# A change to a kernel

A Trainium2 kernel in raw Bass. Each change is traced through the code before it is run; then its result is given, and at the end why.

## The inputs

From the reference program:

~~~python
kernel_name = 'mk_gnn_resnorm_d1_gnn_r8_697fc6'
~~~

The reference program's inputs, by name, type and shape:

~~~text
x: float32 [6250, 256]
src: int32 [100000]
dst: int32 [100000]
L0_gnn_Wq: float32 [256, 256]
L0_gnn_bq: float32 [256]
L0_gnn_Wk: float32 [256, 256]
L0_gnn_bk: float32 [256]
L0_gnn_Wv: float32 [256, 256]
L0_gnn_bv: float32 [256]
L0_gnn_Wp: float32 [256, 256]
L0_gnn_bp: float32 [256]
L0_gnn_ln_g: float32 [256]
L0_gnn_ln_b: float32 [256]
L0_gnn_W1: float32 [1024, 256]
L0_gnn_b1: float32 [1024]
L0_gnn_W2: float32 [256, 1024]
L0_gnn_b2: float32 [256]
~~~

## The kernel

This version passes the check below. Parts that the changes do not touch are left out, as marked.

~~~python
import concourse.bass as bass
from concourse import mybir
from contextlib import ExitStack
P = 128
C, H = 256, 8
HD = C // H
HIDDEN = 4 * C
KC = C // P
FC = HIDDEN // P
ACC = C + H
KVW = 2 * C + H
TILES = 4
SLOTS = 8
HALF_TURN = SLOTS // 2
HALF = 16
WIN = 32
PAUSE = 64
WINDOW_STARTS = (0, 10, 25, 41)
PAIR_TILES = 2 * TILES
STORE_ROWS = 80
FIRST_OUT = WIN
CLIP = 10.0
SCALE = float(HD) ** -0.5
EPS = 1e-5
ROOT_SHARE = float(C) ** -0.5
ROOT_STEPS = 3 + 3 + 5 + 1
NORM_STEPS = 2 + ROOT_STEPS
ROOT_MAGIC = float(0x5F3759DF)
NO_NODE = 1 << 20
SB = 2 * P
# ... lines 31 to 36 left out
X_TILE = TILES - 1
X_FIRST = 3
X_ODD = 7
X_SLOT = 7
EX_COL = 0
IOTA_COL = 2 * TILES * H
GENERAL_STEPS = 15 + FC + 2 * NORM_STEPS
def configure(nodes, edges):
    global NODES, EDGES, BATCHES, PAIRS, TURNS, HALVES, EDGE_COLS, FULL_TILES, REST
# ... lines 46 to 48 left out
    HALVES = -(-edges // (P * HALF))
    BATCHES = HALVES * HALF // TILES
    PAIRS = BATCHES // 2
    TURNS = -(-(BATCHES + 3) // SLOTS)
# ... lines 53 to 57 left out
    X_TILES += [divmod(2 * p + 5, SLOTS) + (X_TILE,) for p in range(X_ODD)]
    X_TILES += [(turn, X_SLOT, X_TILE) for turn in range(TURNS) if x_turn(turn)]
    EDGE_COLS = BATCHES * TILES
    FULL_TILES, REST = divmod(edges, P)
# ... lines 62 to 66 left out
    SUPERBLOCKS = -(-nodes // SB)
    FIRST_ROWS = nodes - (SUPERBLOCKS - 1) * SB
# ... lines 69 to 73 left out
def x_turn(turn):
    return not isinstance(turn, int) or X_TURN <= turn < LOOP_FROM + 2 * LOOPED
def x_early(turn, i):
    p = 4 * turn + i // 2 if isinstance(turn, int) else X_ODD
    return X_FIRST + p if p < X_ODD else None
def x_tiles(turn, i):
    if not isinstance(turn, int):
        return (X_TILE,) if i == X_SLOT else ()
    return tuple(t for u, b, t in X_TILES if (u, b) == (turn, i))
def x_index(turn, i):
    if not isinstance(turn, int):
        return turn + (x_index(LOOP_FROM, i) - LOOP_FROM)
    return max(k for k, (u, b, t) in enumerate(X_TILES) if (u, b) == (turn, i))
def kv_done(turn, i):
    if isinstance(turn, int):
        return sum(16 * (TILES - len(x_tiles(u, i))) for u in range(turn + 1))
    each = 16 * (TILES - len(x_tiles(turn, i)))
    return turn * each + (kv_done(LOOP_FROM, i) - LOOP_FROM * each)
configure(6250, 100000)
def gnn_program(nc, xT, x, x_src, w_qkvT, b_kv, wpT, b_rows, ln_gb, w1T, b1, w2T, edge_src, edge_dst, edge_dstT,
# ... lines 94 to 97 left out
    q_dram = nc.dram_tensor("q_rows", [Q_UNITS * SB, 2 * C], f32r).ap()
# ... lines 99 to 101 left out
    with ctx:
        def sb(name, shape, dt=f32, stack=ctx):
            return stack.enter_context(nc.sbuf_tensor(name, shape, dt))
        def sem(name):
            return ctx.enter_context(nc.semaphore(name))
# ... lines 107 to 134 left out
        dst_rows = sb("dst_rows", [P, 2, HALF_TURN * P], i32)
        distance = sb("distance", [P, 2 * P])
        onehotT = sb("onehotT", [P, 4, 2 * P], f32r)
        idle_rows = sb("idle_rows", [P, 2, TILES, PAUSE])
        onehot = sb("onehot", [P, 4, PAIR_TILES, WIN])
        qwin = sb("qwin", [P, 4, 2, C], f32r)
# ... lines 141 to 147 left out
        den = sb("den", [P, 2, H])
        rden = sb("rden", [P, 2, H])
# ... lines 150 to 171 left out
        tile_start = sb("tile_start", [P, 2, TILES], f32, early)
# ... lines 173 to 178 left out
        kv = sb("kv", [P, SLOTS, TILES, KVW])
        prod = sb("prod", [P, 2, TILES * C])
        staged = sb("staged", [P, 2, ACC])
        clipped = sb("clipped", [P, 2, TILES * H])
        score = sb("score", [P, 2, TILES * H])
        quad = ctx.enter_context(nc.psum_tensor("quad", [P, 4, 512], f32))
        bank4 = ctx.enter_context(nc.psum_tensor("bank4", [P, 512], f32))
        bank5 = ctx.enter_context(nc.psum_tensor("bank5", [P, 512], f32))
# ... lines 187 to 224 left out
        s_qwin = [sem(f"q_window_in{t}") for t in range(4)]
        s_kv = [sem(f"kv_in{t}") for t in range(SLOTS)]
# ... lines 227 to 237 left out
        s_qe = sem("q_rows_ready")
        s_prod = sem("prod_ready")
        s_score = sem("score_ready")
        s_clip = sem("clipped_ready")
        s_exp = sem("exp_ready")
        s_ev = sem("weighted_ready")
# ... lines 244 to 303 left out
        def weight_part(t):
            return (slice(t, t + 1), slice(C, 3 * C)) if t < KC else (slice(0, KC), slice(0, C))
        early_x = [xq_sb[:], wvT[:].rearrange("p (k n) -> p k n", k=KC)]
        early_q = [q_next[:], qwin[:, 0:2]]
# ... lines 308 to 312 left out
        def exists(n, count):
            return 0 <= n < count if isinstance(n, int) else True
# ... lines 315 to 323 left out
        def gathered(n):
            if not isinstance(n, int) or n < SLOTS:
                return TILES
            return sum((n // 2 * PAIR_TILES + 2 * t + n % 2) * P < EDGES for t in range(TILES))
        def moments_done(turn):
            return turn + max(turn - 2, 0) if isinstance(turn, int) else 2 * turn - 2
        def pairs_needed(s):
            return min(4 * s + 3, PAIRS) if isinstance(s, int) else 4 * s + 3
# ... lines 332 to 359 left out
        def divide_sums():
            return nc.vector.tensor_tensor(wv[:].rearrange("p a (h d) -> p a h d", d=HD),
                                           agg_in[:, :, 0:C].rearrange("p a (h d) -> p a h d", d=HD),
                                           rden[:].unsqueeze(3).broadcast_to([P, 2, H, HD]), ALU.mult)
# ... lines 364 to 383 left out
        def bias_matmul(rows, col):
            cols = slice(col, col + rows.shape[1])
            nc.tensor.matmul(rows, one_rows[:], bias_rows[:, cols], start=True, stop=False)
# ... lines 387 to 407 left out
        def scale_hT():
            for k in range(KC):
                last = nc.scalar.activation(hT[:, k], bank7[:, k * SB:(k + 1) * SB], ACT.Identity,
                                            scale=lngb_sb[:, k, 0:1], bias=lngb_sb[:, k, 1:2])
# ... lines 412 to 444 left out
        def inverse_roots(tiles, step):
            y, v, half, r, t, shift = (root[:, tiles, c:c + 1] for c in range(6))
            step(nc.vector.tensor_scalar(v, mv[:, tiles, 1:2], EPS, None, ALU.add))
            step(nc.vector.tensor_scalar(half, v, -0.5, None, ALU.mult),
                 nc.vector.tensor_scalar(t.bitcast(i32), v.bitcast(i32), 1, None, ALU.logical_shift_right))
            step(nc.vector.tensor_scalar(y.bitcast(i32), t.bitcast(i32), -1.0, ROOT_MAGIC, ALU.mult, ALU.add))
            step(nc.vector.tensor_tensor(t, y, y, ALU.mult))
            step(nc.vector.tensor_tensor(t, t, half, ALU.mult))
            step(nc.vector.scalar_tensor_tensor(y, t, 1.5, y, ALU.add, ALU.mult))
            step(nc.vector.tensor_tensor(t, y, y, ALU.mult))
            step(nc.vector.tensor_tensor(r, t, v, ALU.mult))
            step(nc.vector.tensor_scalar(t, r, 0.375, -1.25, ALU.mult, ALU.add))
            step(nc.vector.tensor_tensor(t, t, r, ALU.mult))
            step(nc.vector.scalar_tensor_tensor(y, t, 1.875, y, ALU.add, ALU.mult))
            step(nc.vector.scalar_tensor_tensor(shift, mv[:, tiles, 0:1], -1.0, y, ALU.mult, ALU.mult))
        def scale_rows(to, rows, first, tiles=range(2)):
            for a in tiles:
                last = nc.scalar.activation(to[:, a], rows[:, a], ACT.Identity, scale=root[:, first + a, 0:1],
                                            bias=root[:, first + a, 5:6])
            return last
        def norm_rows(to, rows, first):
            for a in range(2):
                last = nc.vector.tensor_scalar(to[:, a], rows[:, a], mv[:, first + a, 0:1],
                                               root[:, first + a, 0:1], ALU.subtract, ALU.mult)
            return last
        def node_rows(s, dram, rows):
            if isinstance(s, int) and s == 0:
# ... lines 472 to 484 left out
        def _(sp):
            def load_weight(t):
                ks, cols = weight_part(t)
                sp.dma_start(wqkv_in[:, ks, cols], w_qkvT.rearrange("(k p) n -> p k n", p=P)[:, ks, cols])\
# ... lines 489 to 495 left out
            def load_destination_rows(turn, t):
                cols = bass.ds(turn * (SLOTS * P) + t * (HALF_TURN * P), HALF_TURN * P)
                sp.dma_start(dst_rows[:, t], edge_dstT[:, cols]).then_inc(s_drow[t], 16)
# ... lines 499 to 525 left out
            for e in range(EARLY_Q):
                sp.wait_ge(s_qb, EARLY_Q + e + 1)
                sp.dma_start(q_rows_dram[e * SB:(e + 1) * SB, :].rearrange("(a p) n -> p a n", p=P),
                             unit_parts(early_q[e]))\
                    .then_inc(s_qst, 16)
            def pair_base(p):
                sp.sem_inc(s_gate_sp, 1)
# ... lines 533 to 539 stand in the diff
                                 q_rows_dram[bass.ds(base + WINDOW_STARTS[i], WIN), :])\
                        .then_inc(s_qwin[slot], 16)
            def load_next_rows(turn, t):
                sp.wait_ge(s_ohT, 4 * turn + 2 * t + 2)
                sp.sem_inc(s_gate_sp, 1)
                load_destination_rows(turn + 1, t)
            def load_sources(turn, parity, t):
# ... lines 547 to 549 left out
                buffer = 2 * parity + t
                sp.dma_start(src_sb[:, buffer], edge_src[:, bass.ds((2 * turn + (4 + t)) * HALF, HALF)])\
                    .then_inc(s_src[buffer], 16)
# ... lines 553 to 573 left out
            def load_weights(turn, i):
# ... lines 575 to 580 left out
                if (turn, i) in ((1, 3), (1, 5)):
                    fs = slice((i // 4) * FC // 2 * P, (i // 4 + 1) * FC // 2 * P)
# ... lines 583 to 609 left out
            def edges(turn, r, parity):
                for i in range(SLOTS):
                    n = SLOTS * turn + i
                    done = 4 * turn + i // 2 - 2
                    if i == 0 and exists(turn - 1, Q_UNITS - EARLY_Q):
                        sp.wait_ge(f_qst, 16 * turn)
                    elif i == 0 and isinstance(turn, int) and turn > 0:
                        sp.wait_ge(f_qst, 16 * (Q_UNITS - EARLY_Q))
                    if i % 2 == 1 and exists(done, PAIRS):
                        store_sums(done, (i // 2 + 2) % 4)
# ... lines 620 to 623 left out
                    if i % 4 == 3 and (not isinstance(turn, int) or 2 * turn + 4 + i // 4 < HALVES):
# ... lines 625 to 629 left out
                    if isinstance(turn, int):
# ... lines 631 to 637 left out
                    if i == 5 and isinstance(turn, int) and turn == TURNS - 1:
# ... lines 639 to 650 left out
            for a in range(2):
                sp.wait_ge(f_out, SUPERBLOCKS + a)
                first = (last - 1) * SB + FIRST_ROWS + a * P
                sp.dma_start(out[first:first + P, :], y_out[:, a]).then_inc(f_st, 16)
            sp.wait_ge(f_st, 16 * (SUPERBLOCKS + 1))
            def general():
                sp.sem_inc(g_turn, 1)
                def window(w):
                    sp.wait_ge(g_turn, w * (HALVES * HALF) + 1)
                    sp.sem_inc(s_gate_sp, 1)
                    sp.dma_start(row_parts(qwin[:, 0]), q_rows_dram[bass.ds(w * P, P), :]).then_inc(g_q, 16)
# ... lines 662 to 686 left out
        def _(pool):
# ... lines 688 to 700 left out
            for i in range(TILES):
                if i:
                    pool.wait_ge(s_placer, i)
                nc.gpsimd.iota(place_row[WIN * i:WIN * (i + 1), :], [[0, 1]], base=WINDOW_STARTS[i],
# ... lines 705 to 707 left out
            pool.wait_ge(s_placer, TILES)
# ... lines 709 to 721 left out
            def pause(parity, t, last):
                done = nc.gpsimd.iota(idle_rows[:, parity, t], [[1, PAUSE]], base=0, channel_multiplier=0,
                                      allow_small_or_imprecise_dtypes=True)
                if last:
                    done.then_inc(s_pause, 1)
            def edges(turn, r, parity):
                for i in range(SLOTS):
                    n = SLOTS * turn + i
                    buffer = 2 * parity + i // 4
                    if not exists(n, BATCHES):
                        continue
                    if i % 4 == 0:
                        pool.wait_ge(s_src[buffer], 16 * (r + 1))
                    if exists(n - SLOTS, BATCHES):
                        pool.wait_ge(s_part, n - SLOTS + 1)
                        pool.sem_inc(s_gate_pool, 1)
                    if exists(n - 2, BATCHES):
# ... lines 739 to 741 left out
                    for t in range(tiles):
                        col = (i % 4) * TILES + t
                        gather_rows(kv[:, i, t, 0:2 * C], src_sb[:, buffer, col:col + 1]).then_inc(s_kv[i], 16)
                        pause(i % 2, t, t == tiles - 1)
            turns(pool, edges)
            def general():
                def group(n, g):
                    pool.wait_ge(g_src, 16 * (n + 1))
                def tile(m, n, i):
                    pool.wait_ge(g_turn, m + 1)
                    pool.sem_inc(s_gate_pool, 1)
                    gather_rows(kv[:, 0, 0, 0:2 * C], src_sb[:, 0, i:i + 1]).then_inc(g_kv[i], 16)
# ... lines 754 to 756 left out
        def _(pe):
# ... lines 758 to 762 left out
            def first_rows(rows):
                x_hi, x_lo = ([xT_parts[:, 0, part, k, 0:P] for k in range(KC)] for part in range(2))
                w_hi, w_lo = ([wkv_sb[:, part, k] for k in range(KC)] for part in range(2))
# ... lines 766 to 776 left out
            for u in range(UNITS):
                if u:
                    pe.wait_ge(s_xlo, u + 1)
                for a in range(kv_halves(u)):
# ... lines 781 to 783 left out
                    if n == 0:
                        first_rows(quad[:, 0, :]).then_inc(s_mm, 1)
                        continue
                    split_matmul(quad[:, n % 4, :], [(
                        [xT_parts[:, u % 2, part, k, a * P:(a + 1) * P] for part in range(2)],
                        [wkv_sb[:, part, k] for part in range(2)],
                    ) for k in range(KC)]).then_inc(s_mm, 1)
            def early_units():
# ... lines 792 to 795 left out
                for e in range(EARLY_Q):
                    n = KV_HALVES + e
                    pe.wait_ge(s_kvb, n - 3)
                    bias_twice(quad[:, n % 4], BQ)
                    for a in range(2):
                        rows = quad[:, n % 4, a * C:(a + 1) * C]
# ... lines 802 to 804 left out
                    last.then_inc(s_qm, 1)
                for e in range(EARLY_Q):
                    pe.wait_ge(s_qb, e + 1)
                    subtract_rounded(quad[:, (KV_HALVES + e) % 4], early_q[e]).then_inc(s_qm, 1)
            def merge(p, slot):
                pe.wait_ge(s_stc, p + 1)
# ... lines 811 to 827 stand in the diff
                if slot % 2 == 0 and exists(p - 1, PAIRS):
                    pe.wait_ge(s_accc, p)
                for i in range(TILES):
                    last = nc.tensor.matmul(bank4[WIN * i:WIN * (i + 1), 0:ACC],
                                            onehot[:, slot // 2, TILES * (slot % 2) + i, :], kv[:, slot, i, C:KVW],
                                            start=(slot % 2 == 0 and (i > 0 or not exists(p - 1, PAIRS))),
                                            stop=(slot % 2 == 1), skip_group_check=(i == 0))
                last.then_inc(s_part, 1)
# ... lines 836 to 856 left out
            def first_x_tiles():
                pe.wait_ge(s_xe, 16 * X_EARLY)
                transpose_x(0, x_rows(0), bank7, 0)
                transpose_x(1, x_rows(1), bank7, SB)
                transpose_x(2, x_rows(2), bank4, 0)
                project_x(0, hT[:, :, 0:P])
# ... lines 863 to 869 stand in the diff
                pe.wait_ge(f_wv, s + 1)
                if exists(s + 1, Q_UNITS - EARLY_Q):
                    pe.wait_ge(f_qb, 2 * s + 4)
                if exists(s - 2, SUPERBLOCKS):
                    pe.wait_ge(f_z, s - 1)
                wv_transposes().then_inc(f_wvT, 1)
            def project_out(s):
                pe.wait_ge(f_wvTc, s + 1)
                if isinstance(s, int) and s == 0:
# ... lines 879 to 885 left out
            def ffn1(s, pair):
                pe.wait_ge(f_hT, s + 1)
                if pair == 0 and isinstance(s, int) and s == 0:
# ... lines 889 to 892 left out
            def ffn2(s, part):
                if part == 0 and isinstance(s, int) and s == 0:
                    pe.wait_ge(s_w2, 32)
                if part == 0:
                    pe.wait_ge(f_gelu, s + 1)
                    if exists(s + 1, SUPERBLOCKS):
                        pe.wait_ge(f_x2, s + 2)
                    else:
                        pe.wait_ge(f_z, s)
                last = ffn2_part(F2_PARTS[part])
# ... lines 903 to 920 stand in the diff
            def node_steps(turn, i):
                ends = isinstance(turn, int) and turn == TURNS - 1
                if i <= 3 and exists(turn - 2, SUPERBLOCKS):
                    ffn1(turn - 2, i)
                early_x = x_early(turn, i)
                if early_x and i % 2 == 0:
                    pe.wait_ge(s_xkv, early_x)
                    transpose_x(early_x, x_rows(early_x))
                if early_x and i % 2 == 1:
                    project_x(early_x, xgT)
                if i + 3 == X_SLOT and x_turn(turn):
                    if exists(turn - 2, SUPERBLOCKS):
                        pe.wait_ge(f_ev, 4 * (turn - 1))
                    k = x_index(turn, X_SLOT)
                    pe.wait_ge(s_xrow, k - X_EARLY + 1)
                    transpose_x(k, distance)
                if i + 2 == X_SLOT and x_turn(turn):
                    project_x(x_index(turn, X_SLOT), xgT)
                if i == 1 and exists(turn, Q_UNITS - EARLY_Q):
                    project_q(turn)
                if i == 2 and exists(turn, Q_UNITS - EARLY_Q):
                    pe.wait_ge(f_qb, 2 * turn + 1)
                    subtract_rounded(bank6, q_next).then_inc(f_qm, 1)
                if i == 3 and exists(turn - 1, SUPERBLOCKS):
                    transpose_wv(turn - 1)
                if i == 4 and exists(turn - 1, SUPERBLOCKS):
                    project_out(turn - 1)
                if i == 7 and not ends and exists(turn - 1, SUPERBLOCKS):
                    transpose_h(turn - 1)
                if i >= 5 and not ends and exists(turn - 2, SUPERBLOCKS):
                    ffn2(turn - 2, i - 5)
# ... lines 952 to 963 left out
            pe.wait_ge(s_prod, BATCHES)
            ffn2_part(range(FC), quad[:, 1]).then_inc(f_f2, 1)
# ... lines 966 to 984 left out
            pe.wait_ge(s_ev, BATCHES)
            pe.wait_ge(f_x2, s + 1)
            for a, bank in enumerate((bank5, bank6)):
                rows = bank[:, 0:C]
                bias_matmul(rows, B2)
                for f in range(FC):
                    if a == 0:
                        pe.wait_ge(f_tail, FC + f + 1)
                    done = nc.tensor.matmul(rows, hid[:, f, a * P:(a + 1) * P], w2_sb[:, f * C:(f + 1) * C],
                                            start=False, stop=(f == FC - 1))
                done.then_inc(f_f2, 1)
            def general():
                def tile(m, n, i):
# ... lines 998 to 1000 left out
                    nc.tensor.matmul(quad[:, 0, 0:C], onehotT[:, 0, 0:P], qwin[:, 0, 0], start=True, stop=False)
                    nc.tensor.matmul(quad[:, 0, 0:C], onehotT[:, 0, 0:P], qwin[:, 0, 1], start=False, stop=True)\
                        .then_inc(g_qe, 1)
                    pe.wait_ge(g_ev, m + 1)
                    nc.tensor.matmul(bank5[:, 0:ACC], distance[:, 0:P], kv[:, 0, 0, C:KVW], start=True, stop=True)\
# ... lines 1006 to 1010 left out
                def nodes(s):
                    done = GENERAL_STEPS * s
                    pe.wait_ge(g_node, done + 3)
                    wv_transposes().then_inc(g_node, 1)
                    pe.wait_ge(g_node, done + 5)
                    out_projection().then_inc(g_node, 1)
                    done = done + 8 + NORM_STEPS + 1
                    pe.wait_ge(g_node, done)
                    h_transposes().then_inc(g_node, 1)
                    for pair in range(FC // 2):
                        pe.wait_ge(g_node, done + 2 + 2 * pair)
                        ffn1_pair(pair).then_inc(g_node, 1)
                    pe.wait_ge(g_node, done + 3 + FC)
# ... lines 1024 to 1027 left out
        def _(act):
# ... lines 1029 to 1046 left out
                    act.wait_ge(s_rows, 16 * 3)
                    nc.scalar.activation(bias_rows[0:1], bias_in[:], ACT.Copy).then_inc(s_bias, 1)
            def transposed_onehots(p, slot, uses):
                act.wait_ge(s_drow[slot // 2], 16 * uses)
                if exists(p - 1, PAIRS):
                    act.wait_ge(s_ohT, p)
                nc.scalar.activation(distance[:], dst_rows[:, slot // 2, slot % 2 * 2 * P:(slot % 2 + 1) * 2 * P],
# ... lines 1054 to 1069 stand in the diff
                if exists(p - 2, PAIRS):
                    act.wait_ge(s_mrg, p - 1)
                nc.scalar.activation(staged[:, slot % 2], bank4[:, 0:ACC], ACT.Copy).then_inc(s_stc, 1)
            def copy_sums(p, slot):
                act.wait_ge(s_mrg, p + 1)
                if exists(p - 2, PAIRS):
                    act.wait_ge(s_aggst, 16 * (p - 1))
                nc.scalar.activation(acc_sb[:, slot % 2], bank4[:, 0:ACC], ACT.Copy).then_inc(s_accc, 1)
            def select_carry(p, slot):
                nc.scalar.activation(place[:, slot % 2, 0:1], carry_all[:, bass.ds(p, 1)], ACT.Copy).then_inc(s_csel, 1)
# ... lines 1080 to 1087 left out
            def copy_x_rows(turn):
                k = x_index(turn, X_SLOT)
                act.wait_ge(s_ohT, 4 * turn + 4)
                if isinstance(turn, int) and turn == X_TURN:
# ... lines 1092 to 1099 left out
            def copy_x_kv(k, batch, tile, bank=bank7):
                turn, i = batch
                act.wait_ge(s_xkvm, k + 1)
                if exists(turn - 1, TURNS):
                    act.wait_ge(s_part, SLOTS * (turn - 1) + i + 1)
                nc.scalar.activation(kv[:, i, tile, 0:2 * C], bank[:], ACT.Copy).then_inc(s_xkv, 1)
# ... lines 1106 to 1118 left out
            def row_moments(rows, first, steps):
                tiles = slice(first, first + 2)
                for a in range(2):
                    done = nc.scalar.activation(hn[:, a], rows[:, a], ACT.Copy,
                                                accum_out=row_sums[:, first + a:first + a + 1])
                done.then_inc(f_sum, 1)
                act.wait_ge(f_sum, steps + 1)
                nc.scalar.activation(mv[:, tiles, 0], row_sums[:, tiles], ACT.Copy, scale=1.0 / C)
                nc.scalar.activation(minus_mean[:, tiles], row_sums[:, tiles], ACT.Copy, scale=-ROOT_SHARE / C)\
                    .then_inc(f_sum, 1)
                act.wait_ge(f_sum, steps + 2)
                for a in range(2):
                    done = nc.scalar.activation(hn[:, a], rows[:, a], ACT.Square, scale=ROOT_SHARE,
                                                bias=minus_mean[:, first + a:first + a + 1],
                                                accum_out=mv[:, first + a, 1:2])
                done.then_inc(f_mom, 1)
# ... lines 1135 to 1140 left out
            def norm_h(c):
                act.wait_ge(f_ln, ROOT_STEPS * (c + 1))
                if exists(c - 1, SUPERBLOCKS):
                    act.wait_ge(f_hTp, c)
                scale_rows(hn, x2, 0).then_inc(f_hn, 1)
# ... lines 1146 to 1165 left out
            def gelu(s, fs=range(FC)):
                act.wait_ge(f_ev, 4 * s + 4)
                done = gelu_hidden(fs)
                if fs.stop == FC:
                    done.then_inc(f_gelu, 1)
            def last_gelus(s):
                act.wait_ge(f_f2, s)
                for f in range(FC):
                    act.wait_ge(f_f1, 4 * s + f // 2 + 1)
                    nc.scalar.activation(hid[:, f], quad[:, (2, 3, 0, 1)[f // 2], f % 2 * SB:(f % 2 + 1) * SB],
                                         ACT.Gelu, bias=b1_sb[:, f:f + 1]).then_inc(f_tail, 1)
            def node_steps(turn, i):
                ends = isinstance(turn, int) and turn == TURNS - 1
                early_x = x_early(turn, i)
                if early_x and i % 2 == 1:
                    copy_x_kv(early_x, X_TILES[early_x][0:2], X_TILE)
                if i + 1 == X_SLOT and x_turn(turn):
                    copy_x_kv(x_index(turn, X_SLOT), (turn, X_SLOT), X_TILE)
                if i == 2 and exists(turn, Q_UNITS - EARLY_Q):
                    copy_q(turn)
                if i == 3 and exists(turn, Q_UNITS - EARLY_Q):
                    copy_q_rest(turn)
                if i + 4 == X_SLOT and x_turn(turn):
                    copy_x_rows(turn)
                if early_x and i % 2 == 0:
                    copy_x_columns(early_x)
                if i + 3 == X_SLOT and x_turn(turn):
                    copy_x_columns(x_index(turn, X_SLOT))
                if i <= 3 and exists(turn - 2, SUPERBLOCKS):
                    ffn1_bias(turn - 2, i)
                if i == 3 and exists(turn - 1, SUPERBLOCKS):
                    copy_wv(turn - 1)
                if i == 4 and not ends and exists(turn - 2, SUPERBLOCKS):
                    gelu(turn - 2)
                if i == 1 and not ends and exists(turn - 3, SUPERBLOCKS):
                    z_moments(turn)
                if i == 5 and not ends and exists(turn - 1, SUPERBLOCKS):
                    x2_moments(turn)
                if i == 7 and not ends and exists(turn - 1, SUPERBLOCKS):
                    scale_h(turn - 1)
# ... lines 1206 to 1231 stand in the diff
            for part in range(2):
                for e in range(EARLY_Q):
                    act.wait_ge(s_qm, EARLY_Q * part + e + 1)
                    nc.scalar.activation(early_q[e][:, :, part], q_of(quad[:, (KV_HALVES + e) % 4]), ACT.Copy)\
                        .then_inc(s_qb, 1)
            nc.scalar.activation(bank5[:, IOTA_COL:IOTA_COL + WIN], iota_row[:, 0:WIN], ACT.Copy).then_inc(s_iota, 1)
            act.wait_ge(s_start, 1)
# ... lines 1239 to 1250 left out
            norm_h(s)
# ... lines 1252 to 1259 left out
            def general():
                def tile(m, n, i):
                    act.wait_ge(g_ohT, m + 1)
                    nc.scalar.activation(onehotT[:, 0, 0:P], bank4[:, 0:P], ACT.Copy).then_inc(g_ohTc, 1)
                    act.wait_ge(g_clip, m + 1)
                    nc.scalar.activation(kv[:, 0, 0, 2 * C:KVW], clipped[:, 0, 0:H], ACT.Exp, scale=SCALE)\
                        .then_inc(g_exp, 1)
                general_tiles(act, tile=tile)
                def nodes(s):
                    done = GENERAL_STEPS * s
                    act.wait_ge(g_node, done + 4)
                    copy_wvT().then_inc(g_node, 1)
                    done = done + 8 + NORM_STEPS + 1
                    act.wait_ge(g_node, done + 1)
                    scale_hT().then_inc(g_node, 1)
                    for pair in range(FC // 2):
                        act.wait_ge(g_node, done + 3 + 2 * pair)
                        bias_pair(pair).then_inc(g_node, 1)
                    act.wait_ge(g_node, done + 2 + FC)
# ... lines 1279 to 1282 left out
        def _(dve):
# ... lines 1284 to 1287 left out
            def add_biases(u):
                for a in range(kv_halves(u)):
# ... lines 1290 to 1293 left out
                    nc.vector.tensor_tensor(kv_out[:, u % ST_SLOTS, a], quad[:, n % 4, :], bkv_sb[:], ALU.add)\
# ... lines 1295 to 1307 left out
            def copy_last_pair(kind, values):
                for odd in range(2):
                    full = (LAST_TILES + 1 - odd) // 2
                    cols = slice(TILES * odd, TILES * odd + full)
                    if full:
                        done = nc.vector.tensor_copy(parts[:, kind, cols],
                                                     values[:, last_pair + cols.start:last_pair + cols.stop])
                if REST and LAST_TILES < PAIR_TILES:
                    c = TILES * (LAST_TILES % 2) + LAST_TILES // 2
                    done = nc.vector.tensor_copy(parts[0:REST, kind, c:c + 1],
                                                 values[0:REST, last_pair + c:last_pair + c + 1])
                return done
            def check_step(k):
# ... lines 1321 to 1325 left out
                if k == 1:
                    dve.wait_ge(s_dloc, 1)
                    dve.wait_ge(s_placer, TILES)
                    for i in range(TILES):
                        nc.vector.memset(tile_start[:, :, i], float(WINDOW_STARTS[i])).then_inc(s_tstart, 1)
                    dve.wait_ge(s_tstart, TILES)
# ... lines 1332 to 1334 left out
                if k == 2:
                    nc.vector.tensor_scalar(minus_start[:], bases_sb[:, 0:PAIRS], place_row[:], -1.0,
                                            ALU.add, ALU.mult).then_inc(s_start, 1)
# ... lines 1338 to 1360 left out
                if k == 11:
                    dve.wait_ge(s_chk, 2)
                    for kind, values, op in kinds:
                        done = nc.vector.tensor_reduce(margins[:, (0, 2, 1)[kind]:(0, 2, 1)[kind] + 1], parts[:, kind],
                                                       AX.X, op)
                    done.then_inc(s_chk, 3)
                if k == 12:
                    dve.wait_ge(s_chk, 5)
                    nc.vector.tensor_scalar(margins[:, 3:4], margins[:, 1:2], -1.0, float(WIN - 1), ALU.mult, ALU.add)\
# ... lines 1370 to 1375 left out
            def set_flag():
                dve.wait_ge(s_chkT, 1)
                dve.wait_ge(s_rise, 1)
                nc.vector.tensor_scalar(slack[:, 0:PAIRS], base_rise[0:1], -1.0, float(STORE_ROWS - 1), ALU.mult, ALU.add)
# ... lines 1380 to 1401 left out
            for u in range(UNITS):
# ... lines 1403 to 1405 left out
                if u == min(BIAS_SPLIT[1], UNITS - 1):
                    dve.wait_ge(s_bias, 1)
                    nc.vector.tensor_tensor(bias_lo[:], bias_in[:], bias_rows[0:1].bitcast(f32), ALU.subtract)\
                        .then_inc(s_bias, 1)
                for k in range(CHECK_STEPS):
                    if u == min(CHECK_FROM + k, UNITS - 1):
# ... lines 1412 to 1418 stand in the diff
                                        dloc[:, bass.ds(p * PAIR_TILES, PAIR_TILES)].unsqueeze(2)
                                        .broadcast_to([P, PAIR_TILES, WIN]),
# ... lines 1421 to 1449 stand in the diff
                                        bank5[:, first:first + TILES * H].rearrange("p (i h) -> p i h", h=H)
                                        .unsqueeze(3).broadcast_to([P, TILES, H, HD]),
                                        ALU.mult).then_inc(s_ev, 1)
            def normalise(s):
                dve.wait_ge(f_agg, 16 * (s + 1))
                if exists(s - 1, SUPERBLOCKS):
# ... lines 1456 to 1483 left out
            def norm_tiles(c):
                return slice(0 if exists(c, SUPERBLOCKS) else 2, 4 if exists(c - 2, SUPERBLOCKS) else 2)
# ... lines 1486 to 1508 left out
            def node_steps(turn, i):
                ends = isinstance(turn, int) and turn == TURNS - 1
                if i == 1 and exists(turn - 2, SUPERBLOCKS):
                    residual_twice(turn - 2)
                if i == 3 and exists(turn - 1, SUPERBLOCKS):
                    normalise(turn - 1)
                if i == 5 and exists(turn - 1, SUPERBLOCKS):
                    residual(turn - 1)
                if i == 5 and ends:
                    norm_moments(turn - 1)
                if i == 6 and exists(turn - 1, SUPERBLOCKS):
                    if not ends:
# ... lines 1521 to 1541 stand in the diff
            s = SUPERBLOCKS - 1
            normalise(s)
            output(s - 2, quad[:, 1])
            residual_twice(s - 1)
            residual(s, last_x)
            norm_moments(s)
            norm_roots(s)
# ... lines 1549 to 1554 left out
            for a, bank in enumerate((bank5, bank6)):
                tiles = slice(2 + a, 3 + a)
# ... lines 1557 to 1561 left out
            def general():
# ... lines 1563 to 1579 left out
                def tile(m, n, i):
# ... lines 1581 to 1584 left out
                    nc.vector.tensor_tensor(prod[:, 0, 0:C], kv[:, 0, 0, 0:C], quad[:, 0, 0:C], ALU.mult)\
                        .then_inc(g_prod, 1)
                    dve.wait_ge(g_prod, m + 1)
                    nc.vector.tensor_reduce(score[:, 0, 0:H], prod[:, 0, 0:C].rearrange("p (h d) -> p h d", d=HD),
                                            AX.X, ALU.add).then_inc(g_score, 1)
                    dve.wait_ge(g_score, m + 1)
                    nc.vector.tensor_scalar(clipped[:, 0, 0:H], score[:, 0, 0:H], CLIP / SCALE, -CLIP / SCALE,
                                            ALU.min, ALU.max).then_inc(g_clip, 1)
                    dve.wait_ge(g_exp, m + 1)
                    nc.vector.tensor_tensor(kv[:, 0, 0, C:2 * C].rearrange("p (h d) -> p h d", d=HD),
                                            kv[:, 0, 0, C:2 * C].rearrange("p (h d) -> p h d", d=HD),
                                            kv[:, 0, 0, 2 * C:KVW].unsqueeze(2).broadcast_to([P, H, HD]),
                                            ALU.mult).then_inc(g_ev, 1)
                    dve.wait_ge(g_acc, m + 1)
                    nc.vector.tensor_tensor(acc_sb[:, 0], acc_sb[:, 0], bank5[:, 0:ACC], ALU.add)\
# ... lines 1600 to 1606 left out
                def nodes(s):
# ... lines 1608 to 1620 left out
                    moments(slice(0, 2), step)
                    inverse_roots(slice(0, 2), step)
# ... lines 1623 to 1626 left out
                    moments(slice(2, 4), step)
                    inverse_roots(slice(2, 4), step)
# ... lines 1629 to 1632 left out
def kernel(**inputs):
# ... lines 1634 to 1642 left out
    order = np.arange(EDGE_COLS).reshape(PAIRS, TILES, 2).transpose(0, 2, 1).reshape(-1)
    tiles_dst = dst.reshape(EDGE_COLS, P)[order]
    rows_dst = np.full((TURNS * SLOTS, TILES, P), NO_NODE, dst.dtype)
    rows_dst[:BATCHES] = tiles_dst.reshape(BATCHES, TILES, P)
    firsts = np.minimum(np.arange(PAIRS) * PAIR_TILES * P, EDGES - 1)
    bases = np.concatenate([np.zeros(1, dst.dtype), dst[firsts[1:]], np.full(1, NODES - 1, dst.dtype)])
    arrays = {
        "xT": np.concatenate([x.T, np.zeros((C, (Q_UNITS + 1) * SB - NODES), x.dtype)], axis=1),
        "x": x,
        "x_src": src.reshape(EDGE_COLS, P)[order][[(SLOTS * turn + i) * TILES + t for turn, i, t in X_TILES]].T,
# ... lines 1653 to 1661 left out
        "edge_dstT": np.repeat(rows_dst.transpose(1, 0, 2).reshape(TILES, -1), WIN, axis=0),
# ... lines 1663 to 1673 left out
~~~

## The check

Each version is built for the chip and then run in the instruction-level simulator with its race detector on. The run must end, and the outputs must be finite and agree with the reference within bounds. A version can fail by a data race, a semaphore race, a deadlock, NaN or inf, wrong values, a read of memory that it has not written, or a refusal by the build. The simulator fills memory that was never written with NaN and refuses most reads of bytes that still belong to an earlier tile.

## Change 1, to the kernel above

~~~diff
--- before.py
+++ after.py
@@ -533,7 +533,7 @@
                 return sp.value_load(bases_sb[0:1, bass.ds(p, 1)], min_val=0, max_val=NODES - 1)
             def load_q_windows(p, slot):
                 if exists(p - 4, PAIRS):
-                    sp.wait_ge(s_qe, 2 * p - 6)
+                    sp.wait_ge(s_qe, p - 3)
                 base = pair_base(p)
                 for i in range(TILES):
                     sp.dma_start(row_parts(qwin[WIN * i:WIN * (i + 1), slot]),
@@ -811,17 +811,18 @@
                 pe.wait_ge(s_csel, p + 1)
                 nc.tensor.matmul(bank4[:, 0:ACC], place[:, slot % 2], staged[:, slot % 2], start=True, stop=True)\
                     .then_inc(s_mrg, 1)
-            def q_rows(n, slot, p, uses):
-                pe.wait_ge(s_qwin[slot // 2], 64 * uses)
+            def q_rows(p, buffer, uses):
+                pe.wait_ge(s_qwin[buffer], 64 * uses)
                 pe.wait_ge(s_ohT, p + 1)
-                if exists(n - 1, BATCHES):
-                    pe.wait_ge(s_prod, n)
-                cols = slice(slot % 2 * P, (slot % 2 + 1) * P)
-                for part in range(2):
-                    for i in range(TILES):
-                        rows = slice(WIN * i, WIN * (i + 1))
-                        last = nc.tensor.matmul(quad[:, i, 0:C], onehotT[rows, slot // 2, cols],
-                                                qwin[rows, slot // 2, part], start=(part == 0), stop=(part == 1))
+                if exists(p - 1, PAIRS):
+                    pe.wait_ge(s_prod, 2 * p)
+                for b in range(2):
+                    for part in range(2):
+                        for i in range(TILES):
+                            rows = slice(WIN * i, WIN * (i + 1))
+                            last = nc.tensor.matmul(quad[:, i, b * C:(b + 1) * C],
+                                                    onehotT[rows, buffer, b * P:(b + 1) * P],
+                                                    qwin[rows, buffer, part], start=(part == 0), stop=(part == 1))
                 last.then_inc(s_qe, 1)
             def sums(n, slot, p):
                 pe.wait_ge(s_ev, n + 1)
@@ -863,7 +864,7 @@
                 pe.wait_ge(s_xgTc, X_FIRST)
                 project_x(1, hT[:, :, P:SB], bank4)
                 pe.wait_ge(s_qb, 2 * EARLY_Q)
-                q_rows(0, 0, 0, 1)
+                q_rows(0, 0, 1)
                 pe.wait_ge(s_xkv, 1)
                 project_x(2, xgT)
             def transpose_wv(s):
@@ -903,18 +904,17 @@
                 if part == 2:
                     last.then_inc(f_f2, 1)
             def edges(turn, r, parity):
-                for i in range(SLOTS):
-                    n = SLOTS * turn + i
-                    if exists(n + 1, BATCHES):
-                        q_rows(n + 1, (i + 1) % SLOTS, 4 * turn + (i + 1) // 2, turn + (i + 1) // SLOTS + 1)
-                    if i % 2 == 0 and exists(4 * turn + i // 2 - 2, PAIRS):
-                        merge(4 * turn + i // 2 - 2, (i // 2 + 2) % 4)
-                    if i != 5:
-                        node_steps(turn, i)
-                    if exists(n - 2, BATCHES):
-                        sums(n - 2, (i - 2) % SLOTS, 4 * turn + (i - 2) // 2)
-                    if i == 5:
-                        node_steps(turn, i)
+                for j in range(HALF_TURN):
+                    p = 4 * turn + j
+                    if exists(p + 1, PAIRS):
+                        q_rows(p + 1, (j + 1) % 4, turn + (j + 1) // 4 + 1)
+                    if exists(p - 2, PAIRS):
+                        merge(p - 2, (j + 2) % 4)
+                    node_steps(turn, 2 * j)
+                    for b in range(2):
+                        if exists(p - 1, PAIRS):
+                            sums(2 * p - 2 + b, (2 * j - 2 + b) % SLOTS, p - 1)
+                    node_steps(turn, 2 * j + 1)
             def last_ffn1(s, pair, bank):
                 pe.wait_ge(f_hT, s + 1)
                 ffn1_pair(pair, quad[:, bank]).then_inc(f_f1, 1)
@@ -1054,16 +1054,16 @@
                                      ACT.Abs, bias=minus_start[:, bass.ds(p, 1)]).then_inc(s_dist, 1)
                 act.wait_ge(s_dist, p + 1)
                 if exists(p - 4, PAIRS):
-                    act.wait_ge(s_qe, 2 * p - 6)
+                    act.wait_ge(s_qe, p - 3)
                 nc.scalar.activation(onehotT[:, slot], distance[:], ACT.Relu, scale=-1.0, bias=one_col[:])                    .then_inc(s_ohT, 1)
-            def exponent(n, slot):
-                act.wait_ge(s_clip, n + 1)
-                if exists(n - 1, BATCHES):
-                    act.wait_ge(s_ev, n)
-                first = EX_COL + slot % 2 * TILES * H
-                nc.scalar.activation(bank5[:, first:first + TILES * H], clipped[:, slot % 2], ACT.Exp, scale=SCALE)
-                nc.scalar.activation(kv[:, slot, :, 2 * C:KVW],
-                                     clipped[:, slot % 2].rearrange("p (i h) -> p i h", h=H),
+            def exponents(p, buffer):
+                act.wait_ge(s_clip, p + 1)
+                if exists(p - 1, PAIRS):
+                    act.wait_ge(s_ev, 2 * p)
+                nc.scalar.activation(bank5[:, EX_COL:EX_COL + 2 * TILES * H],
+                                     clipped[:].rearrange("p b x -> p (b x)"), ACT.Exp, scale=SCALE)
+                nc.scalar.activation(kv[:, 2 * buffer:2 * buffer + 2, :, 2 * C:KVW],
+                                     clipped[:].rearrange("p b (i h) -> p b i h", h=H),
                                      ACT.Exp, scale=SCALE).then_inc(s_exp, 1)
             def stage(p, slot):
                 act.wait_ge(s_part, 2 * p + 2)
@@ -1206,26 +1206,26 @@
                 if i == 7 and exists(turn - 3, SUPERBLOCKS):
                     norm_out(turn - 1)
             def edges(turn, r, parity):
-                for i in range(SLOTS):
-                    n = SLOTS * turn + i
-                    if exists(n - 1, BATCHES):
-                        exponent(n - 1, (i - 1) % SLOTS)
-                    done = 4 * turn + i // 2 - 2
-                    if i % 2 == 0 and exists(done, PAIRS):
-                        copy_sums(done, (i // 2 + 2) % 4)
-                    if i % 2 == 0 and exists(done + 1, PAIRS):
-                        select_carry(done + 1, (i // 2 + 3) % 4)
-                    if isinstance(turn, int) and n == BATCHES:
+                for j in range(HALF_TURN):
+                    p = 4 * turn + j
+                    if exists(p - 1, PAIRS):
+                        exponents(p - 1, (j - 1) % 4)
+                    if exists(p - 2, PAIRS):
+                        copy_sums(p - 2, (j + 2) % 4)
+                    if exists(p - 1, PAIRS):
+                        select_carry(p - 1, (j + 3) % 4)
+                    if isinstance(turn, int) and p == PAIRS:
                         gelu(SUPERBLOCKS - 3, range(FC // 2))
-                    node_steps(turn, i)
-                    if i % 2 == 1 and exists(done + 1, PAIRS):
-                        stage(done + 1, (i // 2 + 3) % 4)
-                    if isinstance(turn, int) and n == BATCHES + 1:
+                    node_steps(turn, 2 * j)
+                    if exists(p + 2, PAIRS):
+                        transposed_onehots(p + 2, (j + 2) % 4, turn + j // 2 + 1)
+                    if j == 3 and exists(turn - 1, SUPERBLOCKS):
+                        norm_h(turn - 1)
+                    node_steps(turn, 2 * j + 1)
+                    if exists(p - 1, PAIRS):
+                        stage(p - 1, (j + 3) % 4)
+                    if isinstance(turn, int) and p == PAIRS:
                         gelu(SUPERBLOCKS - 3, range(FC // 2, FC))
-                    if i % 2 == 0 and exists(4 * turn + i // 2 + 2, PAIRS):
-                        transposed_onehots(4 * turn + i // 2 + 2, (i // 2 + 2) % 4, turn + i // 4 + 1)
-                    if i == 6 and exists(turn - 1, SUPERBLOCKS):
-                        norm_h(turn - 1)
             act.wait_ge(s_const, 9)
             nc.scalar.activation(minus_ident[:], ident[:], ACT.Copy, scale=-1.0)
             act.wait_ge(s_kvb, KV_HALVES)
@@ -1412,7 +1412,7 @@
                         check_step(k)
             def onehots(p, slot):
                 if exists(p - 1, PAIRS):
-                    dve.wait_ge(s_exp, 2 * p - 1)
+                    dve.wait_ge(s_exp, p)
                 if exists(p - 4, PAIRS):
                     dve.wait_ge(s_part, 2 * p - 6)
                 nc.vector.tensor_tensor(onehot[:, slot],
@@ -1421,29 +1421,30 @@
                                         bank5[:, IOTA_COL:IOTA_COL + WIN].unsqueeze(1)
                                         .broadcast_to([P, PAIR_TILES, WIN]),
                                         ALU.is_equal)
-            def products(n, slot, turn):
+            def products(n, slot, turn, p):
                 dve.wait_ge(s_kv[slot], kv_done(turn, slot) - 16 * (TILES - gathered(n)))
                 if x_tiles(turn, slot):
                     dve.wait_ge(s_xkv, x_index(turn, slot) + 1)
-                dve.wait_ge(s_qe, n + 1)
+                dve.wait_ge(s_qe, p + 1)
                 if exists(n - 2, BATCHES):
                     dve.wait_ge(s_score, n - 1)
-                nc.vector.tensor_tensor(prod[:, slot % 2].rearrange("p (i c) -> p i c", c=C), kv[:, slot, :, 0:C],
-                                        quad[:, :, 0:C], ALU.mult).then_inc(s_prod, 1)
-            def scores(n, slot):
+                b = slot % 2
+                nc.vector.tensor_tensor(prod[:, b].rearrange("p (i c) -> p i c", c=C), kv[:, slot, :, 0:C],
+                                        quad[:, :, b * C:(b + 1) * C], ALU.mult).then_inc(s_prod, 1)
+            def scores(n, slot, p):
                 dve.wait_ge(s_prod, n + 1)
-                if exists(n - 2, BATCHES):
-                    dve.wait_ge(s_clip, n - 1)
+                if exists(p - 1, PAIRS):
+                    dve.wait_ge(s_clip, p)
                 nc.vector.tensor_reduce(score[:, slot % 2], prod[:, slot % 2].rearrange("p (h d) -> p h d", d=HD),
                                         AX.X, ALU.add).then_inc(s_score, 1)
-            def clip(n, slot):
-                dve.wait_ge(s_score, n + 1)
-                if exists(n - 2, BATCHES):
-                    dve.wait_ge(s_exp, n - 1)
-                nc.vector.tensor_scalar(clipped[:, slot % 2], score[:, slot % 2], CLIP / SCALE, -CLIP / SCALE,
-                                        ALU.min, ALU.max).then_inc(s_clip, 1)
-            def weight(n, slot):
-                dve.wait_ge(s_exp, n + 1)
+            def clip(p):
+                dve.wait_ge(s_score, 2 * p + 2)
+                if exists(p - 1, PAIRS):
+                    dve.wait_ge(s_exp, p)
+                nc.vector.tensor_scalar(clipped[:].rearrange("p b x -> p (b x)"), score[:].rearrange("p b x -> p (b x)"),
+                                        CLIP / SCALE, -CLIP / SCALE, ALU.min, ALU.max).then_inc(s_clip, 1)
+            def weight(n, slot, p):
+                dve.wait_ge(s_exp, p + 1)
                 first = EX_COL + slot % 2 * TILES * H
                 nc.vector.tensor_tensor(kv[:, slot, :, C:2 * C].rearrange("p i (h d) -> p i h d", d=HD),
                                         kv[:, slot, :, C:2 * C].rearrange("p i (h d) -> p i h d", d=HD),
@@ -1521,21 +1522,23 @@
                         dve.wait_ge(f_mom, moments_done(turn))
                     norm_roots(turn - 1)
             def edges(turn, r, parity):
-                for i in range(SLOTS):
-                    n = SLOTS * turn + i
-                    if exists(n - 1, BATCHES):
-                        clip(n - 1, (i - 1) % SLOTS)
-                    if exists(n, BATCHES):
-                        products(n, i, turn)
-                    if i % 2 == 0 and exists(4 * turn + i // 2, PAIRS):
-                        onehots(4 * turn + i // 2, i // 2)
-                    if exists(n - 2, BATCHES):
-                        weight(n - 2, (i - 2) % SLOTS)
-                    node_steps(turn, i)
-                    if exists(n, BATCHES):
-                        scores(n, i)
-                    if i == 0 and exists(turn - 3, SUPERBLOCKS):
+                for j in range(HALF_TURN):
+                    p = 4 * turn + j
+                    if exists(p, PAIRS):
+                        for b in range(2):
+                            products(2 * p + b, 2 * j + b, turn, p)
+                        onehots(p, j)
+                    for b in range(2):
+                        if exists(p - 1, PAIRS):
+                            weight(2 * p - 2 + b, (2 * j - 2 + b) % SLOTS, p - 1)
+                        if exists(p, PAIRS):
+                            scores(2 * p + b, 2 * j + b, p)
+                    if exists(p, PAIRS):
+                        clip(p)
+                    node_steps(turn, 2 * j)
+                    if j == 0 and exists(turn - 3, SUPERBLOCKS):
                         output(turn - 3)
+                    node_steps(turn, 2 * j + 1)
             dve.wait_ge(s_iota, 1)
             set_flag()
             turns(dve, edges)
~~~

### Trace

1. Hunks in diff order.
- SP `load_q_windows`: wait on `s_qe` becomes `p - 3`; guards `qwin[:, slot]`.
- PE `q_rows(p, buffer, uses)`: one call per pair, writing both 256-column halves of the four `quad` banks; waits `s_qwin`, `s_ohT`, `s_prod >= 2 * p`; one `s_qe` increment per pair.
- PE start: `q_rows(0, 0, 1)`.
- PE `edges`: a loop over `j`: `q_rows(p + 1)`, `merge(p - 2)`, `node_steps(2j)`, two `sums`, `node_steps(2j + 1)`.
- ACT `transposed_onehots`: wait on `s_qe` becomes `p - 3`.
- ACT `exponents`: both halves of `clipped` into `bank5` columns 0 to 63 and two `kv` slots; one `s_exp` per pair.
- ACT `edges`: a loop over `j`, with `exponents`, `copy_sums`, `select_carry` ahead of `node_steps(2j)`.
- DVE `onehots`, `products`, `scores`, `clip`, `weight`: counts per pair for `s_exp`, `s_clip`, `s_qe`.
- DVE `edges`: both `products` of the pair first, then `onehots`, `weight`/`scores`, `clip`, two node steps.

2. Sizes. `configure(6250, 100000)`: HALVES = ceil(100000/2048) = 49, BATCHES = 49*16/4 = 196, PAIRS = 98, TURNS = ceil(199/8) = 25. BATCHES is even, so every pair is whole.

3. Do the `s_qe` counts still guard the buffers? `q_rows(k)` brings `s_qe` to k + 1. Buffer p % 4 was last read by `q_rows(p - 4)`, giving p - 3. Both `load_q_windows` and `transposed_onehots` use `p - 3`. `products` waits `p + 1`. The counts match.

4. Does the second half's `start=True` destroy the first? The Trainium skill's PSUM page says that a starting matmul clears bits over the whole bank in its quadrants, but not data. For bank i, the order is b=0 part 0, b=0 part 1, b=1 part 0, b=1 part 1; MATMULs complete in program order. The b=0 group is closed before b=1 clears anything. Row tile i always writes bank i, so different row tiles do not share a bank. 512 fp32 columns fill exactly 2 KiB.

5. Do DVE reads of `quad` meet PE writes? `q_rows(p + 1)` waits `s_prod >= 2 * p + 2`, so both products of pair p are done; the products of p + 1 wait on `s_qe`. Each is ordered by a semaphore.

6. `bank5`: ACT writes exponentials while DVE reads iota and exponentials. `exponents(p)` waits `s_clip >= p + 1` and `s_ev >= 2 * p`. Weight 2p - 1 comes after `onehots(p)` on the strict-FIFO DVE, and `onehots(p)` itself waits `s_exp >= p`. The two engines alternate.

7. `prod`, `score`, `clipped`: `products(n)` waits for score n - 2; `scores` waits `s_clip >= p`, the clip of p - 1; `clip(p)` waits `s_score >= 2p + 2` and `s_exp >= p`. The flat view of `clipped` is `[P, 64]`, matching the 64 columns at EX_COL. IOTA_COL = 64 stays untouched.

8. First trips for progress. At p = 0 DVE needs `s_qe >= 1`, given by the starting `q_rows(0, 0, 1)`. PE `q_rows(1)` waits `s_prod >= 2`. Neither `merge` nor `sums` exists yet. At p = 1 ACT's `exponents(0)` needs `s_clip >= 1`, from DVE's previous trip. At p = 2 `copy_sums(0)` needs `s_mrg >= 1` from `merge(0)`, which PE reaches after `q_rows(3)`, which needs `s_prod >= 6`, i.e. both products of pair 2. So ACT's `node_steps(2j)` at pair p now runs only after both products of pair p. Does any product of that same pair need those node steps?

9. `products` has a wait other than gathers and `s_qe`: `if x_tiles(turn, slot): dve.wait_ge(s_xkv, x_index(turn, slot) + 1)`. Early x tiles sit at batch 2p + 5, and ACT copies them in `node_steps` at odd i of pair p (`x_early` gives index 3 + p). Batch 2p + 5 belongs to pair p + 2, so the copy is two pairs ahead and no trouble arises.

10. Steady x tiles: `X_TILES += [(turn, X_SLOT, X_TILE) ...]` with X_SLOT = 7, batch 8*turn + 7. ACT copies it under `if i + 1 == X_SLOT and x_turn(turn): copy_x_kv(x_index(turn, X_SLOT), (turn, X_SLOT), X_TILE)`, so at i = 6. Batch 8*turn + 7 is the second batch of pair 4*turn + 3, and i = 6 is `node_steps(turn, 2j)` with j = 3: the same pair.

11. Run j = 3, p = 4*turn + 3 of such a turn.
- DVE: `products(2p + 1, 7, turn, p)` waits `s_xkv >= x_index(turn, 7) + 1`.
- ACT: that increment is in `node_steps(turn, 6)`, behind `copy_sums(p - 2)`, which waits `s_mrg >= p - 1`.
- PE: the increment taking `s_mrg` to p - 1 is in `merge(p - 2)`, behind `q_rows(p + 1)`, which waits `s_prod >= 2 * p + 2`.
- `s_prod` reaches 2p + 2 only when `products(2p + 1)` completes on DVE.

This is a ring of DVE, ACT and PE. As an example with turn = 5: p = 23, DVE waits before product 47, ACT waits `s_mrg >= 22`, PE waits `s_prod >= 48` while it stands at 47.

12. Can any link be passed otherwise? `s_xkv` gains one per `copy_x_kv`, and the copies run in index order, so index k needs its own copy. `s_prod` is incremented only by `products` in this phase. `merge` is called only after `q_rows` in the trip. `exists(p + 1, PAIRS)` holds for 4*turn + 4 < 98, i.e. turn <= 23, and `exists(p - 2, PAIRS)` holds as well. The old code escaped because at i = 6 PE's `q_rows(n + 1)` waited only for `s_prod >= n + 1` with n = 8*turn + 6, i.e. through batch 8*turn + 6, before the merge; product 8*turn + 7 came a step later.

13. Is such a turn present? X_TURN's value is left out. But `x_index` takes a `max` over (LOOP_FROM, 7), symbolic turns return `(X_TILE,)` at slot 7, and `x_turn` is true for every symbolic turn. So the x path at slot 7 is used in the looped turns at least.

14. Remaining places. `copy_x_rows` waits `s_ohT >= 4*turn + 4`, given by `transposed_onehots(4*turn + 3)` before `node_steps(3)` at j = 1, and `distance` is rewritten at j = 2 after `node_steps(4)`. That part is consistent. `stage(p - 1)` after the sums is also reachable.

15. Weighing: the counts, banks and buffers are consistently converted, and no race was found. The ring in step 11 holds on every schedule, because each wait sits in program order on its own engine. The forecast is that the three engines stop in the first turn whose slot-7 x tile is copied in steady fashion, so the run does not end.

Verdict before the run: it deadlocks (chance of passing: 4 in 100).

### Result

The version deadlocked.

~~~text
DeadlockException: Deadlock detected!
simulate(): machine quiescent with 37 timeline(s) still parked — deadlock:
  core 0 I-3517: parked on SemWait { wait: SyncWait { sync_type: semaphore, id: 182, ant_name: Some("tiles_summed"), wait_mode: sem_ge_imm, wait_value: Some(21), wait_reg: None }, receive_overhead_ns: 8 }
  core 0 I-5454: parked on SemWait { wait: SyncWait { sync_type: semaphore, id: 177, ant_name: Some("prod_ready"), wait_mode: sem_ge_imm, wait_value: Some(24), wait_reg: None }, receive_overhead_ns: 29 }
~~~

## Trying a fix

Step 11 found the ring. `prod_ready` 24 is PE in `q_rows(12)`: turn 2, p = 11, product 23 missing. `tiles_summed` 21 fits Pool's `s_part` wait for batch 28, a bystander. Calling `merge(p - 2)` before `q_rows(p + 1)` frees `copy_sums`, then the x copy.

~~~diff
--- before.py
+++ after.py
@@ -907,8 +907,8 @@
                 for j in range(HALF_TURN):
                     p = 4 * turn + j
+                    if exists(p - 2, PAIRS):
+                        merge(p - 2, (j + 2) % 4)
                     if exists(p + 1, PAIRS):
                         q_rows(p + 1, (j + 1) % 4, turn + (j + 1) // 4 + 1)
-                    if exists(p - 2, PAIRS):
-                        merge(p - 2, (j + 2) % 4)
                     node_steps(turn, 2 * j)
                     for b in range(2):
~~~

`merge(p - 2)` needs only `stage(p - 2)` and `select_carry(p - 2)` from ACT's previous trip, and `project_x` for slot 7 ran at i = 5. ACT can therefore reach the x copy without product 2p + 1. `bank4` keeps its order of merge, copy and sums; no count changes. The new risk is a wait of PE on the end of ACT's previous trip, or a fault in unprinted node steps that the ring hid. Chance of passing: 83 in 100.

The patched version passed the check.

The pass confirms that placing `merge(p - 2)` first cuts the ring; no second fault showed, and the patched version was not run on a chip. It is a cure that keeps the pairing. It gives up an overlap: `q_rows(p + 1)` can no longer start before `stage(p - 2)` and `select_carry(p - 2)` are done. That slot 7 of turn 2 holds an x tile rests on the left-out X_TURN. No other printed place needs the mend.

## Why change 1 failed

The rule comes from the code: semaphore waits that need each other in program order on three engines cannot be satisfied on any schedule. A chip would stop too; the Trainium skill's page on debugging hangs names unsatisfiable semaphore waits as a usual cause (not run).

Before the change, the wait per batch protected these lines: at i = 6 PE asked for products only through batch 8*turn + 6 before its merge, so the x copy never depended on the product that needed it.

The trace in hindsight. Step 11 decided it, and its example, turn 5 with p = 23, recounts correctly. At the reported stop the same formulas give p = 11, with `s_mrg >= 10` on ACT. The message prints only two of the 37 parked waits, so the waits of ACT and DVE at the stop are read from the code.

Step 13 could not read X_TURN from the left-out lines and argued from the symbolic turns. The stop fits turn 2, earlier than the example. This agrees with step 9, whose early tiles end at batch 17, leaving batch 23 as the first slot-7 tile after them.

Step 12's account of the old kernel holds, and it points at the order of `q_rows` and `merge` that the patched version reverses.

To carry over. When work is regrouped into larger steps, and a wait then covers the whole group, check every side producer that any batch of the group needs: its increment must not sit behind a wait that, directly or through other engines, needs the work that waits for that increment.
